# A change to a kernel

A Trainium2 kernel in raw Bass. Each change is traced through the code before it is run; then its result is given, and at the end why.

## The inputs

From the reference program:

~~~python
kernel_name = 'mk_recurrent_d1_jaxref_r8_98e8c6'
~~~

The reference program's inputs, by name, type and shape:

~~~text
L0_attn_hidden_states: float32 [8, 512, 128]
L0_attn_in_proj_w: float32 [512, 128]
L0_attn_conv_w: float32 [256, 32, 4]
L0_attn_conv_b: float32 [256]
L0_attn_ln_g: float32 [256]
L0_attn_ln_b: float32 [256]
L0_attn_fc_w: float32 [128, 256]
L0_attn_fc_b: float32 [128]
L0_attn_cproj_w: float32 [256, 128]
L0_attn_cproj_b: float32 [256]
L0_attn_out_w: float32 [128, 256]
L0_ffn_ln1_w: float32 [128]
L0_ffn_ln1_b: float32 [128]
L0_ffn_w_qkv: float32 [128, 384]
L0_ffn_w_proj: float32 [128, 128]
L0_ffn_ln2_w: float32 [128]
L0_ffn_ln2_b: float32 [128]
L0_ffn_gate_w: float32 [128, 8]
L0_ffn_gate_b: float32 [8]
L0_ffn_w1: float32 [8, 128, 512]
L0_ffn_w2: float32 [8, 512, 128]
~~~

## The kernel

This version passes the check below. Parts that the changes do not touch are left out, as marked.

~~~python
from contextlib import ExitStack
import numpy as np
import concourse.bass as bass
from concourse import mybir
F32 = mybir.dt.float32
FR = mybir.dt.float32r
BF16 = mybir.dt.bfloat16
I32 = mybir.dt.int32
U32 = mybir.dt.uint32
ALU = mybir.AluOpType
ACT = mybir.ActivationFunctionType
AX = mybir.AxisListType
P = 128
EPS = 1e-5
NB, L, D = 8, 512, 128
NT = L // P
CI = 256
NC = CI // P
TAPS = 4
H = 16
DK = D // H
HG = 4
NG = H // HG
PADL = TAPS - 1
NE = 8
HID = 512
NHC = HID // P
SCALE = float(DK) ** -0.5
ROW = 4 * D + 1
SEG = NB * L + 2 * P
TILE = 2 * P
N_TILES = NB * L // TILE + NE
BUFS = 4
PASSES = N_TILES // BUFS
NO_TOKEN = 2.0 ** 20
N_ST = H * NT
EARLY = 24
AHEAD = 38
M_TWO_BANKS = 48
C_END = 104
C_ROW = 96
FIRST = {"ident": P, "ones_pattern": HG, "ln1_w": 1, "ln1_b": 1, "w_qkv": 3 * D}
SETUP = {"conv_blk": TAPS * NC * P, "w_h": NC * D, "cproj": NC * D}
MAIN = {"w_gT": CI, "conv_b": NC, "ln_g": NC, "ln_b": NC, "fcT": NC * D, "fc_b": 1, "cproj_b": NC, "outT": NC * D,
        "w_proj": D, "ln2_w": 1, "ln2_b": 1, "gate_w": NE, "gate_b": NE, "expert_rank": NE, "segment_start": NE,
        "token_no": NT, "before": P, "tile_no": N_TILES, "tile_edges": N_TILES - NE}
HL_PRODUCTS = ((0, 0), (1, 0), (0, 1))
def fused_block(nc, ins, out):
    x, first_pack, setup_pack, main_pack, w_exp = ins
    x_v = x.rearrange("b (t p) d -> b p t d", p=P)
    out_v = out.rearrange("b (t p) d -> b p t d", p=P)
    qk_dram = nc.dram_tensor("qk_dram", [P, 4, L], F32, kind="Internal").ap()
    rows_dram = nc.dram_tensor("rows_dram", [NE * SEG + TILE, ROW], F32, kind="Internal").ap()
    out_rows = out.rearrange("b t d -> (b t) d")
    with ExitStack() as ctx:
        def sb(name, shape, dt=F32):
            return ctx.enter_context(nc.sbuf_tensor(name, shape, dt))
        def sem(name):
            return ctx.enter_context(nc.semaphore(name))
        ps = ctx.enter_context(nc.psum_tensor("ps", [P, 8, 512], F32))
        prob = sb("prob", [P, 2 * HG, NT, L])
        room = prob[:].rearrange("p a t n -> p (a t n)")
        n_setup = sum(SETUP.values())
# ... lines 64 to 73 left out
        def chunked(name):
            return loaded[name].rearrange("p (c d) -> p c d", c=NC)
        blk_sb = loaded["conv_blk"].rearrange("p (j c n) -> p j c n", j=TAPS, c=NC)
        w_h_sb, cproj_sb, fcT_sb, outT_sb = chunked("w_h"), chunked("cproj"), chunked("fcT"), chunked("outT")
# ... lines 78 to 175 left out
        def carve(shape):
# ... lines 177 to 182 left out
            if len(shape) == 3:
                got = got.rearrange("p (a b c) -> p a b c", a=shape[0], b=shape[1])
            return got
        rt = [carve([2, ROW]) for _ in range(BUFS)]
        wt = [carve([2 * HID]) for _ in range(BUFS)]
# ... lines 188 to 199 left out
        names = """parted first_loaded setup_loaded main_loaded setup_dve setup_pe setup_act w_high zeros_set ones_set
            x_loaded x_aggr x_var xp_chain x_r1 xn_part xn_ready xT_done xnT_high xnT_split xn1T_ready qk_done qk_high qk_split qk_spilled
            v_done v_ready
            gate_done tanh_ready u_ready conv_done hm_ready sq_ready sums_done srow_ready statT_done h_chain h_var_ready
            h_rs_ready diag_ready rbc_done rbc_ready z_done zr_ready zb_ready tz_ready s1_ready sT_done sT_ready
            stok_done stok_ready xrow_loaded norow_ready no_next
# ... lines 206 to 211 left out
        S = {n: sem(n) for n in names}
        rt_loaded = [sem(f"rt_loaded{r}") for r in range(BUFS)]
        wt_loaded = [sem(f"wt_loaded{r}") for r in range(BUFS)]
        out_stored = [sem(f"out_stored{r}") for r in range(BUFS)]
        stacked = [sem(f"stacked{half}") for half in range(2)]
        c_placed = [sem(f"c_placed{g}") for g in range(NG)]
        def part(eng):
            eng.sem_inc(S["parted"])
        def expert_tiles(eng, step):
            for r in range(BUFS):
                step(r, r, True, False)
            with eng.Fori(1, PASSES - 1) as n:
                for r in range(BUFS):
                    step(n * BUFS + r, r, False, False)
            for r in range(BUFS):
                step((PASSES - 1) * BUFS + r, r, False, True)
        def loads_of(i, r):
            return 16 // BUFS * (i - r) + 16
        def m_bank(i):
            if i < EARLY:
                return i % 3
            return i % 2 if i < M_TWO_BANKS else (3, 0, 1)[(i - M_TWO_BANKS) % 3]
        def e_bank(n):
            return 4 + n % 2 if n < N_ST // 2 else (4, 5, 3)[(n - N_ST // 2) % 3]
        def early(step):
            return (EARLY - NT) * step // (HG * NT - 4)
        def scored(step):
            return AHEAD + (N_ST - AHEAD) * step // (2 * HG * NT)
        def batches(eng, body):
            body(0, True, False, False, 2)
            body(1, False, True, False, 2)
            with eng.Fori(2, NB - 2) as b:
                body(b, False, False, False, 2)
            body(NB - 2, False, False, False, 1)
            body(NB - 1, False, False, True, 0)
        with nc.Block() as block:
            @block.sync
            def _(sp):
                def load_x(b, first):
                    if not first:
                        sp.wait_ge(S["xn_ready"], b)
                    sp.dma_start(x_tok[:], x_v[b]).then_inc(S["x_loaded"], 16)
                def spill_qk(b, first):
                    sp.wait_ge(S["qk_split"], 2 * b + 2)
                    sp.dma_start(qk_dram, qk_hl[:].bitcast(F32)).then_inc(S["qk_spilled"], 16)
                def stack_qk(b, half, copies):
                    groups = slice(half * NG // 2, (half + 1) * NG // 2)
                    for copy in copies:
                        q_piece, k_piece = ((0, 2), (1, 2), (0, 3))[copy]
                        rows = slice(32 * copy, 32 * copy + 32)
                        src = qk_dram[:, q_piece, :].rearrange("(g r) n -> r g n", g=NG)[:, groups, :]
# ... lines 263 to 284 left out
                def body(b, first, second, last, left):
                    if not first:
                        part(sp)
                        sp.wait_ge(S["e_done"], N_ST * b)
                    stack_qk(b, 1, range(3))
                    place_c(b, 0)
                    place_c(b, 1)
                    if left == 2:
                        load_x(b + 2, False)
                    place_c(b, 2)
                    if not first:
                        sp.wait_ge(S["scattered"], 64 * b)
                    sp.dma_start(x_row, x_v[b]).then_inc(S["xrow_loaded"], 16)
                    if not last:
                        for half in range(2):
                            sp.wait_ge(stacked[half], 240 * b + 240)
                        spill_qk(b + 1, False)
                        sp.wait_ge(S["qk_spilled"], 16 * b + 32)
                        part(sp)
                        sp.wait_ge(S["e_done"], N_ST * b + N_ST // 2)
                        stack_qk(b + 1, 0, range(2))
                    place_c(b, 3)
                    if not last:
                        stack_qk(b + 1, 0, range(2, 3))
# ... lines 309 to 316 left out
                sp.wait_ge(S["tiles_ready"], 2)
                def load_tile(i, r, start, end):
                    row_at = sp.value_load(tile_row[0:1, bass.ds(i, 1)], min_val=0, max_val=NE * SEG)
                    exp_at = sp.value_load(tile_exp[0:1, bass.ds(i, 1)], min_val=0, max_val=NE - 1)
# ... lines 321 to 329 left out
            def _(pe):
# ... lines 331 to 338 left out
                def p_xn(b):
                    pe.wait_ge(S["xn_part"], b + 1)
                    for t in range(NT):
                        last = tr(ps[:, 2, t * P:(t + 1) * P], xn[:, t, :], ident[:])
                    last.then_inc(S["xT_done"], 1)
# ... lines 344 to 349 left out
                def p_q(b):
                    pe.wait_ge(S["xn1T_ready"], b + 1)
                    mm(ps[:, 2, :], wqkv_sb[:, 0:D], xn1T[:], start=True, stop=True).then_inc(S["qk_done"], 1)
# ... lines 353 to 355 left out
                def p_v(b):
                    pe.wait_ge(S["max_done"], N_ST * b + EARLY)
                    for t in range(NT):
                        last = mm(ps[:, 2, t * D:(t + 1) * D], xn1T[:, t * P:(t + 1) * P], wqkv_sb[:, 2 * D:3 * D],
                                  start=True, stop=True, skip_group_check=True)
                    last.then_inc(S["v_done"], 1)
                def a_gate(b, c):
                    pe.wait_ge(S["xnT_split"], b + 1)
                    for n, (w, x_part) in enumerate(HL_PRODUCTS):
                        last = mm(ps[:, 4 + c, :], wg_hl[:, w, c * P:(c + 1) * P], xnT_hl[:, x_part, PADL:PADL + L],
                                  start=(n == 0), stop=(n == 2))
                    last.then_inc(S["gate_done"], 1)
                def a_tap(b, c, j):
                    for n, (w, x_part) in enumerate(HL_PRODUCTS):
                        last = mm(ps[:, 6 + c, :], wc_hl[:, w, j, c * P:(c + 1) * P], xnT_hl[:, x_part, j:j + L],
                                  start=(j == 0 and n == 0), stop=(j == TAPS - 1 and n == 2))
                    if j == TAPS - 1:
                        last.then_inc(S["conv_done"], 1)
                def a_sums(b, c):
                    if c == 0:
                        pe.wait_ge(S["hm_ready"], 2 * b + 2)
                        pe.wait_ge(S["u_ready"], 2 * b + 2)
                        pe.wait_ge(S["sq_ready"], 2 * b + 2)
                    mm(ps[0:32, 4, :], ones[:, 0:32], hm[:, c, :], start=(c == 0), stop=(c == NC - 1),
                       skip_group_check=True)
                    last = mm(ps[32:64, 4, :], ones[:, 0:32], sq[:, c, :], start=(c == 0), stop=(c == NC - 1),
                              skip_group_check=True)
                    if c == NC - 1:
                        last.then_inc(S["sums_done"], 1)
# ... lines 385 to 390 left out
                def a_z(b, c):
                    last = mm(ps[:, 6, :], fcc[:, c, :], hm[:, c, :], start=(c == 0), stop=(c == NC - 1))
                    if c == NC - 1:
                        last.then_inc(S["z_done"], 1)
# ... lines 395 to 404 left out
                def a_s_transpose(b):
# ... lines 406 to 409 left out
                    last.then_inc(S["stok_done"], 1)
                def m_tiles(b, begin, end, first=False):
                    for i in range(begin, end):
                        head, t = i // NT, i % NT
                        if i == 2:
                            pe.wait_ge(S["qk_split"], 2 * b + 2)
                        elif i > M_TWO_BANKS or (i < EARLY and not (first and i < 2)):
                            pe.wait_ge(S["max_done"], N_ST * b + i - 2)
                        elif EARLY <= i < M_TWO_BANKS:
                            pe.wait_ge(S["max_done"], N_ST * b + i - 1)
                        mm(ps[:, m_bank(i), :], q_st[0:C_ROW, head // HG, t * P:(t + 1) * P], k_one[0:C_ROW, head, :],
                           start=True, stop=True).then_inc(S["m_done"], 1)
                def c_transpose(b, g):
                    pe.wait_ge(S["negc_ready"], NG * b + g + 1)
                    for t in range(NT):
                        last = tr(ps[0:2 * HG, 7, t * P:(t + 1) * P], negc[:, g, t, :].bitcast(F32), ident[:])
                    last.then_inc(S["cT_done"], 1)
                def e_step(b, first, g, k):
                    n = g * HG * NT + k
                    if n == N_ST // 2 + 2:
                        pe.wait_ge(S["max_done"], N_ST * (b + 1))
                    elif n > N_ST // 2 + 2:
                        pe.wait_ge(S["exp_done"], N_ST * b + n - 2)
                    elif not (first and n < 2):
                        pe.wait_ge(S["exp_done"], N_ST * b + n - 1)
                    mt = k % NT
                    mm(ps[:, e_bank(n), :], k_one[0:C_END, g * HG + k // NT, mt * P:(mt + 1) * P], q_st[0:C_END, g, :],
                       start=True, stop=True).then_inc(S["e_done"], 1)
                def pv(b, g, mt):
                    if mt == 0:
                        pe.wait_ge(S["exp_done"], H * NT * b + HG * NT * (g + 1))
                        if g > 0:
                            pe.wait_ge(S["yraw_ready"], NG * b + g)
                    for j in range(HG):
                        last = mm(ps[32 * j:32 * j + 32, 6, :], v_sb[:, mt, g * HG + j, :],
                                  prob[:, (g % 2) * HG + j, mt, :], start=(mt == 0), stop=(mt == NT - 1),
                                  skip_group_check=True)
                    if mt == NT - 1:
                        last.then_inc(S["pv_done"], 1)
                def y_transpose(b, g):
                    pe.wait_ge(S["yraw_ready"], NG * b + g + 1)
                    if g > 0:
                        pe.wait_ge(S["ynorm_ready"], NG * b + g)
                    for t in range(NT):
                        last = tr(ps[:, 7, t * P:(t + 1) * P], yraw[:, t * P:(t + 1) * P], ident[:])
                    last.then_inc(S["yT_done"], 1)
                def f_y(b):
                    pe.wait_ge(S["ynorm_ready"], NG * b + NG)
                    for t in range(NT):
                        last = tr(ps[:, 2, t * P:(t + 1) * P], ytok[:, t].rearrange("p g j d -> p (g j d)"), ident[:])
                    last.then_inc(S["ytT_done"], 1)
# ... lines 461 to 466 left out
                def f_xn2(b):
                    pe.wait_ge(S["xn2_ready"], b + 1)
                    for t in range(NT):
                        last = tr(ps[:, 2, t * P:(t + 1) * P], xn2[:, t, :], ident[:])
                    last.then_inc(S["xn2T_done"], 1)
# ... lines 472 to 486 left out
                    at = 2 * NT * NE
                    for t in range(NT):
                        last = mm(ps[:, 3, at:at + NE], ones_bf[:], hot[:, t, :], start=(t == 0), stop=(t == NT - 1),
                                  skip_group_check=True)
                    last.then_inc(S["rank_done"], 1)
                pe.wait_ge(S["first_loaded"], 16)
                p_xn(0)
                p_xn1(0)
                p_q(0)
                p_k(0)
                pe.wait_ge(S["main_loaded"], 16)
                pe.wait_ge(S["setup_dve"], 3)
                for c in range(NC):
                    last = mm(ps[:, 6, 0:D], mean_w[:], fcg[:, c, :], start=(c == 0), stop=(c == NC - 1))
                last.then_inc(S["setup_pe"], 1)
                for c in range(NC):
                    mm(ps[:, 3, 0:1], fcT_sb[:, c, :], lnb_sb[:, c:c + 1], start=(c == 0), stop=(c == NC - 1))
                for c in range(NC):
                    mm(ps[:, 4, 0:1], outT_sb[:, c, :], cpb_sb[:, c:c + 1], start=(c == 0), stop=(c == NC - 1))
                for c in range(NC):
                    last = mm(ps[:, 5, 0:D], cproj_sb[:, c, :], outT_sb[:, c, :], start=(c == 0), stop=(c == NC - 1))
                last.then_inc(S["setup_pe"], 1)
                pe.wait_ge(S["setup_dve"], 10)
                pe.wait_ge(S["setup_act"], 2)
                def a_start(b):
                    m_tiles(b, 24, 25)
                    a_gate(b, 0)
                    p_v(b)
                    m_tiles(b, 25, 26)
                    y_transpose(b - 1, NG - 1)
                    a_gate(b, 1)
                    m_tiles(b, 26, 27)
                    for j, begin, end in ((0, 27, 28), (1, 28, 29), (2, 29, 29), (3, 29, 30)):
                        a_tap(b, 0, j)
                        m_tiles(b, begin, end)
                    pe.wait_ge(S["v_ready"], b + 1)
                    f_y(b - 1)
                    for j, begin, end in ((0, 30, 31), (1, 31, 31), (2, 31, 32), (3, 32, 32)):
                        a_tap(b, 1, j)
                        m_tiles(b, begin, end)
                def body(b, first, second, last, left):
                    if not first:
                        y_transpose(b - 1, NG - 2)
                        pe.wait_ge(S["exp_done"], N_ST * b)
                    if first:
                        for c in range(NC):
                            a_gate(b, c)
                        for c in range(NC):
                            for j in range(TAPS):
                                a_tap(b, c, j)
                        pe.wait_ge(stacked[0], 240)
                        m_tiles(b, 0, 32, True)
                        p_v(b)
                    else:
                        a_start(b)
                    if not first:
                        f_proj(b - 1)
                    pe.wait_ge(stacked[1], 240 * b + 240)
                    m_tiles(b, 32, 33)
                    a_sums(b, 0)
                    m_tiles(b, 33, 34)
                    a_sums(b, 1)
                    m_tiles(b, 34, 35)
                    c_transpose(b, 0)
                    a_z(b, 0)
                    a_stat_transpose(b)
                    m_tiles(b, 35, 36)
                    a_z(b, 1)
                    m_tiles(b, 36, AHEAD)
                    pe.wait_ge(S["h_var_ready"], b + 1)
                    pe.wait_ge(S["srow_ready"], b + 1)
                    for g in range(NG):
                        pe.wait_ge(c_placed[g], 16 * b + 16)
                        for k in range(HG * NT):
                            e_step(b, first, g, k)
                            if g < 2:
                                begin, end = scored(g * HG * NT + k), scored(g * HG * NT + k + 1)
                                if begin <= M_TWO_BANKS < end and not first:
                                    pe.wait_ge(S["base_ready"], b + 1)
                                m_tiles(b, begin, end)
                            if g == 1 and k == 9:
                                pe.wait_ge(S["stok_ready"], b + 1)
                            if g == 1 and k > 8 and k % 2:
                                pv(b, 0, (k - 9) // 2)
                            if g > 1 and k % 4 == 3:
                                pv(b, g - 1, k // 4)
                            if (g, k) == (0, 2):
                                pe.wait_ge(S["crow_ready"], NG * b + 1)
                                a_rbc(b)
                            if (g, k) == (0, 0) and not first:
                                f_xn2(b - 1)
                            if (g, k) == (0, 3) and not first:
                                pe.wait_ge(S["x2_ready"], b)
                                r_logits(b - 1)
                            if (g, k) == (0, 9) and not first:
                                r_ranks(b - 1)
                            if (g, k) == (0, 6):
                                pe.wait_ge(S["rbc_ready"], b + 1)
                                c_transpose(b, 1)
                            if (g, k) == (0, 10):
                                pe.wait_ge(S["crow_ready"], NG * b + 2)
                            if (g, k) in ((0, 10), (0, 11), (0, 12)):
                                a_out(b, k - 10)
                            if (g, k) == (0, 15):
                                a_s_transpose(b)
                            if (g, k) == (1, 4):
                                c_transpose(b, 2)
                            if (g, k) == (2, 3):
                                pe.wait_ge(S["crow_ready"], NG * b + 3)
                                c_transpose(b, 3)
                            if not last:
                                if (g, k) == (0, 13):
                                    if not first:
                                        pe.wait_ge(S["x3T_ready"], b)
                                    p_xn(b + 1)
                                if (g, k) == (1, 1):
                                    p_xn1(b + 1)
                                if (g, k) == (1, 4):
                                    p_q(b + 1)
                                if (g, k) == (1, 8):
                                    p_k(b + 1)
                            if g > 1 and k == 8:
                                if g == 2:
                                    pe.wait_ge(S["crow_ready"], NG * b + NG)
                                y_transpose(b, g - 2)
                            if g == 3 and k >= 4 and not last:
                                if k == 4:
                                    pe.wait_ge(stacked[0], 240 * b + 480)
                                m_tiles(b + 1, early(k - 4), early(k - 3))
                    for mt in range(NT):
                        pv(b, NG - 1, mt)
                        if not last:
                            m_tiles(b + 1, early(12) + mt, early(12) + mt + 1)
                batches(pe, body)
                y_transpose(NB - 1, NG - 2)
                y_transpose(NB - 1, NG - 1)
                f_y(NB - 1)
                f_proj(NB - 1)
                f_xn2(NB - 1)
                r_logits(NB - 1)
                r_ranks(NB - 1)
                def e_transpose(i, r, start):
                    q = r % 2
                    pe.wait_ge(rt_loaded[r], loads_of(i, r))
                    if not (start and r < 2):
                        pe.wait_ge(S["x3s_ready"], i - 1)
                    for h in range(2):
                        last = tr(ps[:, q, h * P:(h + 1) * P], rt[r][:, h, 0:D], ident[:])
                    last.then_inc(S["et_done"], 1)
                def e_hidden(i, r, start):
                    pe.wait_ge(wt_loaded[r], loads_of(i, r))
                    pe.wait_ge(S["x3s_ready"], i + 1)
                    for k in range(NHC):
                        if k % 2 == 0 and not (start and r == 0):
                            pe.wait_ge(S["hid_ready"], 2 * i + k // 2 - 1)
                        last = mm(ps[:, 2 + k // 2, (k % 2) * TILE:(k % 2 + 1) * TILE], wt[r][:, k * P:(k + 1) * P],
                                  x3s[r % 2], start=True, stop=True, skip_group_check=True)
                        if k % 2:
# ... lines 645 to 654 left out
                def e_back(i, r, start):
# ... lines 656 to 661 left out
                    last.then_inc(S["yt_done"], 1)
                def tile(i, r, start, end):
                    e_hidden(i, r, start)
                    if not (start and r == 0):
                        e_back(i - 1, (r - 1) % BUFS, start)
                    if not (end and r == BUFS - 1):
                        e_transpose(i + 1, (r + 1) % BUFS, start and r + 1 < BUFS)
                    e_second(i, r, start)
# ... lines 670 to 674 left out
            def _(act):
                A = nc.scalar.activation
# ... lines 677 to 680 left out
                def p_xT(b, first):
                    act.wait_ge(S["xT_done"], 2 * b + 1)
                    if not first:
                        act.wait_ge(S["conv_done"], 2 * b)
                    A(xnT_hl[:, 0, PADL:PADL + L], ps[:, 2, :], ACT.Copy).then_inc(S["xnT_high"], 1)
                def p_x1T(b, first):
                    act.wait_ge(S["xT_done"], 2 * b + 2)
                    if not first:
                        act.wait_ge(S["v_done"], b)
                    A(xn1T[:], ps[:, 2, :], ACT.Identity, bias=ln1b_sb[:], scale=ln1w_sb[:]).then_inc(S["xn1T_ready"], 1)
                def p_v(b, first):
                    act.wait_ge(S["v_done"], b + 1)
                    if first:
                        act.wait_ge(S["ones_set"], 4)
                    else:
                        act.wait_ge(S["pv_done"], NG * b)
                    for t in range(NT):
                        last = A(v_sb[:, t, :, 0:DK], ps[:, 2, t * D:(t + 1) * D].rearrange("p (h d) -> p h d", h=H),
                                 ACT.Copy)
                    last.then_inc(S["v_ready"], 1)
# ... lines 701 to 714 left out
                def y_copy(b, g, first):
# ... lines 716 to 718 left out
                    A(yraw[:], ps[:, 6, :], ACT.Copy).then_inc(S["yraw_ready"], 1)
                def c_row(b, first, g):
                    act.wait_ge(S["cT_done"], NG * b + g + 1)
                    if g > 0:
                        act.wait_ge(c_placed[g - 1], 16 * b + 16)
                    elif not first:
                        act.wait_ge(c_placed[NG - 1], 16 * b)
                    A(crow[:], ps[0:2 * HG, 7, :], ACT.Copy).then_inc(S["crow_ready"], 1)
# ... lines 727 to 738 left out
                def s_copy(b, first):
                    act.wait_ge(S["stok_done"], b + 1)
                    if not first:
                        act.wait_ge(S["scattered"], 64 * b)
                    A(s_tok, ps[:, 6, :].rearrange("p (t d) -> p t d", t=NT), ACT.Copy).then_inc(S["stok_ready"], 1)
                def f_yTs(b, first):
                    act.wait_ge(S["ytT_done"], b + 1)
                    if not first:
                        act.wait_ge(S["proj_done"], b)
                    A(yTs[:], ps[:, 2, :], ACT.Copy).then_inc(S["yTs_ready"], 1)
                def f_x3T(b, first):
                    act.wait_ge(S["xn2T_done"], b + 1)
                    if not first:
                        act.wait_ge(S["lg_done"], b)
                    A(x3T[:], ps[:, 2, :], ACT.Identity, bias=ln2b_sb[:], scale=ln2w_sb[:]).then_inc(S["x3T_ready"], 1)
                def body(b, first, second, last, left):
                    for c in range(NC):
                        act.wait_ge(S["gate_done"], 2 * b + c + 1)
                        if not first:
                            act.wait_ge(S["u_ready"], 2 * b)
                            act.wait_ge(S["sums_done"], b)
                        A(th[:, c, :], ps[:, 4 + c, :], ACT.Tanh, scale=0.5).then_inc(S["tanh_ready"], 1)
                    p_v(b, first)
                    if not first:
                        f_yTs(b - 1, second)
                    for c in range(NC):
                        act.wait_ge(S["hm_ready"], 2 * b + c + 1)
                        act.wait_ge(S["u_ready"], 2 * b + 2)
                        if not first:
                            act.wait_ge(S["sums_done"], b)
                        A(sq[:, c, :], hm[:, c, :], ACT.Square).then_inc(S["sq_ready"], 1)
                    act.wait_ge(S["sums_done"], b + 1)
                    if not first:
                        act.wait_ge(S["statT_done"], b)
                    A(srow[:], ps[0:64, 4, :], ACT.Copy).then_inc(S["srow_ready"], 1)
                    c_row(b, first, 0)
                    act.wait_ge(S["xn_ready"], b + 1)
                    if not first:
                        act.wait_ge(S["x2_ready"], b)
                    A(xres[:].rearrange("p t d -> p (t d)"), xn[:].rearrange("p t d -> p (t d)"),
                      ACT.Copy).then_inc(S["xres_ready"], 1)
                    for g in range(NG):
                        for k in range(HG * NT):
                            exp_step(b, first, g, k)
                            if (g, k) == (0, 0) and not first:
                                f_x3T(b - 1, second)
                            if (g, k) == (0, 2):
                                act.wait_ge(S["rbc_done"], b + 1)
                                if not first:
                                    act.wait_ge(S["zr_ready"], b)
                                A(rbc[:], ps[:, 7, :], ACT.Copy).then_inc(S["rbc_ready"], 1)
                            if (g, k) == (0, 6):
                                s_tanh(b, first)
                            if (g, k) in ((0, 7), (1, 5), (2, 4)):
                                c_row(b, first, g + 1)
                            if (g, k) == (0, 13):
                                s_bias_add(b, first)
                            if (g, k) == (0, 14) and not last:
                                p_xT(b + 1, False)
                            if (g, k) == (1, 2) and not last:
                                p_x1T(b + 1, False)
                            if (g, k) == (1, 7):
                                s_copy(b, first)
                            if g > 0 and k == HG * NT - 1:
                                y_copy(b, g - 1, first)
                    y_copy(b, NG - 1, first)
                batches(act, body)
                f_yTs(NB - 1, False)
                f_x3T(NB - 1, False)
                act.preload_act_table(ACT.Gelu_apprx_tanh)
                def x3_scale(i, r, start):
                    act.wait_ge(S["et_done"], i + 1)
                    if not (start and r < 2):
                        act.wait_ge(S["hid_done"], 2 * (i - 1))
                    A(x3s[r % 2], ps[:, r % 2, 0:TILE], ACT.Identity, bias=ln2b_sb[:], scale=ln2w_sb[:])\
                        .then_inc(S["x3s_ready"], 1)
                def gelu(i, r, start):
                    for half in range(2):
                        act.wait_ge(S["hid_done"], 2 * i + half + 1)
                        if half == 0 and not (start and r == 0):
                            act.wait_ge(S["ye_done"], i)
                        A(hT[:, 2 * half:2 * half + 2, :], ps[:, 2 + half, :].rearrange("p (k n) -> p k n", k=2),
                          ACT.Gelu_apprx_tanh).then_inc(S["hid_ready"], 1)
                def y_out(i, r, start):
                    act.wait_ge(S["ye_done"], i + 1)
# ... lines 824 to 826 left out
                def tanh_half(i, r, start):
# ... lines 828 to 830 left out
                    A(te, fe, ACT.Tanh, scale=0.5).then_inc(S["te_ready"], 1)
                def tile(i, r, start, end):
                    gelu(i, r, start)
                    if not (end and r == BUFS - 1):
                        x3_scale(i + 1, (r + 1) % BUFS, start and r + 1 < BUFS)
                    if not (start and r == 0):
# ... lines 837 to 842 left out
            def _(pool):
                G = nc.gpsimd
# ... lines 845 to 890 left out
                def body(b, first, second, last, left):
                    if not first:
                        f_rstd(b - 1, second)
                    pool.wait_ge(S["h_var_ready"], b + 1)
                    if not first:
                        pool.wait_ge(S["diag_ready"], b)
                    G.tensor_tensor(h_rs[:], h_ve[:], neg_half[:], ALU.pow).then_inc(S["h_rs_ready"], 1)
                    pool.wait_ge(S["h_rs_ready"], b + 1)
                    if not first:
                        pool.wait_ge(S["rbc_done"], b)
                    G.tensor_tensor(diag[:], ident[:].rearrange("p (o n) -> p o n", o=1).to_broadcast([P, NT, P]),
                                    h_rs[:].rearrange("p (t o) -> p t o", o=1).to_broadcast([P, NT, P]),
                                    ALU.mult).then_inc(S["diag_ready"], 1)
                    pool.wait_ge(S["zr_ready"], b + 1)
                    if not first:
                        pool.wait_ge(S["s1_ready"], b)
                        part(pool)
                    G.tensor_scalar(zb[:], zr[:], fc_bias[:, 0:1], None, ALU.add).then_inc(S["zb_ready"], 1)
                    if not first:
                        number_rows(b - 1, second)
                        scatter_rows(b - 1)
                    if left == 2:
                        p_rstd(b + 2, False)
# ... lines 914 to 918 left out
                scatter_rows(NB - 1)
                def weigh_store(i, r, start, end):
                    pool.wait_ge(S["ge_ready"], i + 1)
                    if not (start and r == 0):
# ... lines 923 to 935 left out
            def _(dve):
                V = nc.vector
# ... lines 938 to 948 left out
                def k_patterns(g):
                    return V.tensor_copy(k_one[:, g * HG:(g + 1) * HG, :],
                                         pat_sb[:].rearrange("p (j o) -> p j o", o=1).to_broadcast([P, HG, L]))
                def p_stats(b, first):
                    dve.wait_ge(S["x_loaded"], 16 * b + 16)
                    if not first:
                        dve.wait_ge(S["xn_ready"], b)
                    for t in range(NT):
                        last = V.bn_stats(x_st[:, t, :], x_tok[:, t, :])
                    last.then_inc(S["x_aggr"], 1)
                    dve.wait_ge(S["x_aggr"], 2 * b + 1)
                    part(dve)
                    for t in range(NT):
                        last = V.bn_aggr(x_mv[:, t, :], x_st[:, t, :])
                    last.then_inc(S["x_aggr"], 1)
                    dve.wait_ge(S["x_aggr"], 2 * b + 2)
                    V.tensor_scalar(x_ve[:], x_mv[:, :, 1], EPS, None, ALU.add).then_inc(S["x_var"], 1)
# ... lines 966 to 1031 left out
                p_stats(1, False)
                def reduce_max(b, first, begin, end):
                    for i in range(begin, end):
                        head, t = i // NT, i % NT
                        dve.wait_ge(S["m_done"], N_ST * b + i + 1)
                        if i == 0 and not first:
                            dve.wait_ge(S["negc_ready"], NG * b)
                        V.tensor_reduce(mx[:, head // HG, t, head % HG:head % HG + 1], ps[:, m_bank(i), :], AX.X,
                                        ALU.max).then_inc(S["max_done"], 1)
                def split_max(b, first, g):
                    dve.wait_ge(S["max_done"], N_ST * b + 16 * (g + 1))
                    if not first:
                        dve.wait_ge(S["cT_done"], NG * b)
                    V.tensor_scalar(negc[:, g, :, 0:HG], mx[:, g, :, :], -1.0, None, ALU.mult).then_inc(S["negh_ready"], 1)
                    dve.wait_ge(S["negh_ready"], NG * b + g + 1)
                    V.scalar_tensor_tensor(negc[:, g, :, HG:2 * HG], mx[:, g, :, :], -1.0,
                                           negc[:, g, :, 0:HG].bitcast(F32), ALU.mult, ALU.subtract)\
                        .then_inc(S["negc_ready"], 1)
                def y_norm(b, first, g):
                    dve.wait_ge(S["yT_done"], NG * b + g + 1)
                    if not (first and g == 0):
                        dve.wait_ge(S["ynorm_ready"], NG * b + g)
                    if g == 0 and not first:
                        dve.wait_ge(S["ytT_done"], b)
                    yv = ps[:, 7, :].rearrange("p (t j r) -> p t j r", t=NT, j=HG)
                    V.reciprocal(rden[:], yv[:, :, :, DK]).then_inc(S["rden_ready"], 1)
                    dve.wait_ge(S["rden_ready"], NG * b + g + 1)
                    V.tensor_tensor(ytok[:, :, g, :, :], yv[:, :, :, 0:DK],
                                    rden[:].rearrange("p t (j o) -> p t j o", o=1).to_broadcast([P, NT, HG, DK]),
                                    ALU.mult).then_inc(S["ynorm_ready"], 1)
# ... lines 1062 to 1089 left out
                def a_u(b, first, c):
                    dve.wait_ge(S["tanh_ready"], 2 * b + c + 1)
                    if not first:
                        dve.wait_ge(S["hm_ready"], 2 * b)
                    V.scalar_tensor_tensor(u[:, c, :], th[:, c, :], 1.0, ps[:, 4 + c, :], ALU.add,
                                           ALU.mult).then_inc(S["u_ready"], 1)
                def a_hm(b, first, c):
                    dve.wait_ge(S["conv_done"], 2 * b + c + 1)
                    dve.wait_ge(S["u_ready"], 2 * b + c + 1)
                    if not first:
                        dve.wait_ge(S["sT_done"], b)
                        dve.wait_ge(S["sq_ready"], 2 * b)
                    V.scalar_tensor_tensor(hm[:, c, :], ps[:, 6 + c, :], half_cb[:, c:c + 1], u[:, c, :], ALU.add,
                                           ALU.mult).then_inc(S["hm_ready"], 1)
                def body(b, first, second, last, left):
                    chain = 3 * b
                    if first:
                        for c in range(NC):
                            a_u(b, first, c)
                        for c in range(NC):
                            a_hm(b, first, c)
                        reduce_max(b, first, 0, 16)
                        split_max(b, first, 0)
                        reduce_max(b, first, 16, 32)
                    else:
                        split_max(b, first, 0)
                        y_norm(b - 1, second, NG - 2)
                        reduce_max(b, first, 24, 25)
                        a_u(b, first, 0)
                        reduce_max(b, first, 25, 26)
                        y_norm(b - 1, second, NG - 1)
                        a_u(b, first, 1)
                        reduce_max(b, first, 26, 29)
                        a_hm(b, first, 0)
                        reduce_max(b, first, 29, 32)
                        a_hm(b, first, 1)
                    split_max(b, first, 1)
                    reduce_max(b, first, 32, 33)
                    if not first:
                        f_stats(b - 1, second)
                    reduce_max(b, first, 33, 35)
                    dve.wait_ge(S["statT_done"], b + 1)
                    if not first:
                        dve.wait_ge(S["h_rs_ready"], b)
                    sums = ps[:, 5, 0:4 * 64].rearrange("p (t r) -> p t r", t=NT)
                    V.tensor_scalar(h_mean[:], sums[:, :, 0], 1.0 / CI, None, ALU.mult).then_inc(S["h_chain"], 1)
                    dve.wait_ge(S["h_chain"], chain + 1)
                    V.tensor_tensor(h_msq[:], h_mean[:], h_mean[:], ALU.mult).then_inc(S["h_chain"], 1)
                    dve.wait_ge(S["h_chain"], chain + 2)
                    V.scalar_tensor_tensor(h_var[:], sums[:, :, 32], 1.0 / CI, h_msq[:], ALU.mult,
                                           ALU.subtract).then_inc(S["h_chain"], 1)
                    dve.wait_ge(S["h_chain"], chain + 3)
                    V.tensor_scalar(h_ve[:], h_var[:], 0.0, EPS, ALU.max, ALU.add).then_inc(S["h_var_ready"], 1)
                    if not first:
                        f_xn2(b - 1, second)
                    reduce_max(b, first, 35, 41)
                    dve.wait_ge(S["z_done"], b + 1)
                    dve.wait_ge(S["rbc_ready"], b + 1)
                    if not first:
                        dve.wait_ge(S["zb_ready"], b)
                    V.tensor_tensor(zr[:], ps[:, 6, :], rbc[:], ALU.mult).then_inc(S["zr_ready"], 1)
                    reduce_max(b, first, 41, 43)
                    if not first:
                        r_first(b - 1, second)
                    reduce_max(b, first, 43, 45)
                    dve.wait_ge(S["tz_ready"], b + 1)
                    dve.wait_ge(S["zb_ready"], b + 1)
                    if not first:
                        dve.wait_ge(S["sT_done"], b)
                    V.scalar_tensor_tensor(s1[:], tz[:], 1.0, zb[:], ALU.add, ALU.mult).then_inc(S["s1_ready"], 1)
                    reduce_max(b, first, 45, 46)
                    if not first:
                        r_place(b - 1, second)
                    reduce_max(b, first, 46, 47)
                    if not last:
                        p_xn(b + 1, False)
                    reduce_max(b, first, 47, 48)
                    split_max(b, first, 2)
                    if not last:
                        p_xn1(b + 1)
                    reduce_max(b, first, 48, 51)
                    if not last:
                        x_split(b + 1, False)
                    reduce_max(b, first, 51, 55)
                    if not last:
                        p_split(b + 1, False, 0)
                    reduce_max(b, first, 55, 59)
                    if not last:
                        p_split(b + 1, False, 1)
                    reduce_max(b, first, 59, N_ST)
                    split_max(b, first, 3)
                    if left == 2:
                        p_stats(b + 2, False)
                    y_norm(b, first, 0)
                    if not last:
                        reduce_max(b + 1, False, 0, early(4))
                    y_norm(b, first, 1)
                    if not last:
                        reduce_max(b + 1, False, early(4), EARLY)
                def step(ins, name, count):
                    ins.then_inc(S[name], 1)
                    dve.wait_ge(S[name], count)
                def wide(a):
                    return a.rearrange("p (t o) -> p t o", o=1).to_broadcast([P, NT, NE])
                def over_tiles(a):
                    return a.rearrange("p (o e) -> p o e", o=1).to_broadcast([P, NT, NE])
                def r_first(b, first):
                    c = 7 * b
                    dve.wait_ge(S["lg_done"], b + 1)
                    step(V.tensor_tensor(lg[:], ps[:, 3, 0:NT * NE].rearrange("p (t e) -> p t e", t=NT),
                                         over_tiles(gb_sb[:]), ALU.add), "r_chain", c + 1)
                    step(V.tensor_reduce(lg_top[:], lg[:], AX.X, ALU.max), "r_chain", c + 2)
                    step(V.tensor_tensor(lg_eq[:], lg[:], wide(lg_top[:]), ALU.is_equal), "r_chain", c + 3)
                    step(V.tensor_tensor(lg_sc[:], lg_eq[:], over_tiles(erank_sb[:]), ALU.mult), "r_chain", c + 4)
                    step(V.tensor_reduce(lg_first[:], lg_sc[:], AX.X, ALU.max), "r_chain", c + 5)
                    if not first:
                        dve.wait_ge(S["rank_done"], b)
                    V.tensor_tensor(hot[:], lg_sc[:], wide(lg_first[:]), ALU.is_equal).then_inc(S["hot_ready"], 1)
                def r_place(b, first):
                    c = 7 * b
                    ranks = ps[:, 3, NT * NE:2 * NT * NE]
                    totals = ps[:, 3, 2 * NT * NE:(2 * NT + 1) * NE]
                    dve.wait_ge(S["hot_ready"], b + 1)
                    dve.wait_ge(S["rank_done"], b + 1)
# ... lines 1214 to 1234 left out
                V.tensor_copy(pad_row[:], base[:]).then_inc(S["pad_row_ready"], 1)
                step(V.tensor_tensor(count[:], base[:], seg_sb[:], ALU.subtract), "tile_chain", 1)
                step(V.tensor_tensor(over, count[:].rearrange("p (e o) -> p e o", o=1).to_broadcast([P, NE, N_TILES - NE]),
                                     edge_sb[:].rearrange("p (o k) -> p o k", o=1).to_broadcast([P, NE, N_TILES - NE]),
                                     ALU.is_gt), "tile_chain", 2)
                step(V.tensor_reduce(tiles[:], over, AX.X, ALU.add), "tile_chain", 3)
                step(V.tensor_tensor_scan(upto[:], tiles[:], zeros8[:], 0.0, ALU.add, ALU.add), "tile_chain", 4)
                step(V.tensor_tensor(past, tno_sb[:].rearrange("p (i o) -> p i o", o=1).to_broadcast([P, N_TILES, NE]),
                                     upto[:].rearrange("p (o e) -> p o e", o=1).to_broadcast([P, N_TILES, NE]), ALU.is_ge), "tile_chain", 5)
                step(V.tensor_reduce(t_exp[:], past, AX.X, ALU.add), "tile_chain", 6)
                step(V.tensor_tensor(past_n, past,
                                     tiles[:].rearrange("p (o e) -> p o e", o=1).to_broadcast([P, N_TILES, NE]), ALU.mult), "tile_chain", 7)
                step(V.tensor_reduce(t_off[:], past_n, AX.X, ALU.add), "tile_chain", 8)
                step(V.tensor_tensor(t_row[:], tno_sb[:], t_off[:], ALU.subtract), "tile_chain", 9)
                step(V.tensor_scalar(t_row2[:], t_row[:], float(TILE), None, ALU.mult), "tile_chain", 10)
                step(V.scalar_tensor_tensor(t_row[:], t_exp[:], float(SEG), t_row2[:], ALU.mult, ALU.add), "tile_chain", 11)
                V.tensor_scalar(tile_row[:], t_row[:], float(NE * SEG), None, ALU.min).then_inc(S["tiles_ready"], 1)
                V.tensor_scalar(tile_exp[:], t_exp[:], float(NE - 1), None, ALU.min).then_inc(S["tiles_ready"], 1)
                def combine(i, r, start, end):
                    dve.wait_ge(S["yt_done"], i + 1)
                    dve.wait_ge(rt_loaded[r], loads_of(i, r))
# ... lines 1256 to 1271 left out
def kernel(L0_attn_hidden_states, L0_attn_in_proj_w, L0_attn_conv_w, L0_attn_conv_b, L0_attn_ln_g, L0_attn_ln_b,
# ... lines 1273 to 1277 left out
    def chunks(a):
        a = np.asarray(a)
        return np.ascontiguousarray(np.moveaxis(a.reshape(-1, P, *a.shape[1:]), 0, 1))
    in_proj = np.asarray(L0_attn_in_proj_w)
    conv_w = np.asarray(L0_attn_conv_w)
# ... lines 1283 to 1334 left out
    ins = [nc.dram_tensor(f"{n}_dram", a.shape, mybir.dt.from_np(a.dtype), kind="ExternalInput").ap()
           for n, a in arrays.items()]
    out = nc.dram_tensor("out_dram", (NB, L, D), F32, kind="ExternalOutput").ap()
    fused_block(nc, ins, out)
    got = run_bass_kernel_spmd(nc, [{f"{n}_dram": a for n, a in arrays.items()}], core_ids=[0])
    return got.results[0]["out_dram"]
~~~

## The check

Each version is built for the chip and then run in the instruction-level simulator with its race detector on. The run must end, and the outputs must be finite and agree with the reference within bounds. A version can fail by a data race, a semaphore race, a deadlock, NaN or inf, wrong values, a read of memory that it has not written, or a refusal by the build. The simulator fills memory that was never written with NaN and refuses most reads of bytes that still belong to an earlier tile. The race detector takes semaphore waits and drains, with what follows from them, as order. Queue order serves between TensorE's matmuls and transposes, except in the row-tile case below; on another engine it does not order a compute instruction's write after an earlier compute instruction's read, whatever the distance. It also counts as data races, when nothing orders them, two engines on one PSUM bank and 32-partition quadrant, reads included; two matmuls from different row tiles of one tiling mode into one bank and quadrant; and two Pool instructions in which different Q7 cores both read or both write the same 16 partitions, the cores being counted from each operand's start partition. A wait on an engine's compute instruction covers its earlier compute instructions. Most reads of SBUF or PSUM bytes last written under another tensor's name are refused, padding included.

## Change 1, to the kernel above

~~~diff
--- before.py
+++ after.py
@@ -34,7 +34,8 @@
 PASSES = N_TILES // BUFS
 NO_TOKEN = 2.0 ** 20
 N_ST = H * NT
-EARLY = 24
+EARLY = 23
+NEXT_AT = 0
 AHEAD = 38
 M_TWO_BANKS = 48
 C_END = 104
@@ -234,7 +235,9 @@
         def e_bank(n):
             return 4 + n % 2 if n < N_ST // 2 else (4, 5, 3)[(n - N_ST // 2) % 3]
         def early(step):
-            return (EARLY - NT) * step // (HG * NT - 4)
+            return (EARLY - NT) * (step - NEXT_AT) // (HG * NT - NEXT_AT)
+        def started(step):
+            return EARLY + (N_ST // 2 - EARLY) * step // 8
         def scored(step):
             return AHEAD + (N_ST - AHEAD) * step // (2 * HG * NT)
         def batches(eng, body):
@@ -509,21 +512,23 @@
                 pe.wait_ge(S["setup_dve"], 10)
                 pe.wait_ge(S["setup_act"], 2)
                 def a_start(b):
-                    m_tiles(b, 24, 25)
+                    def scores(begin, end):
+                        m_tiles(b, started(begin), started(end))
+                    scores(0, 1)
                     a_gate(b, 0)
                     p_v(b)
-                    m_tiles(b, 25, 26)
+                    scores(1, 2)
                     y_transpose(b - 1, NG - 1)
                     a_gate(b, 1)
-                    m_tiles(b, 26, 27)
-                    for j, begin, end in ((0, 27, 28), (1, 28, 29), (2, 29, 29), (3, 29, 30)):
+                    scores(2, 3)
+                    for j, begin, end in ((0, 3, 4), (1, 4, 5), (2, 5, 5), (3, 5, 6)):
                         a_tap(b, 0, j)
-                        m_tiles(b, begin, end)
+                        scores(begin, end)
                     pe.wait_ge(S["v_ready"], b + 1)
                     f_y(b - 1)
-                    for j, begin, end in ((0, 30, 31), (1, 31, 31), (2, 31, 32), (3, 32, 32)):
+                    for j, begin, end in ((0, 6, 7), (1, 7, 7), (2, 7, 8), (3, 8, 8)):
                         a_tap(b, 1, j)
-                        m_tiles(b, begin, end)
+                        scores(begin, end)
                 def body(b, first, second, last, left):
                     if not first:
                         y_transpose(b - 1, NG - 2)
@@ -609,14 +614,14 @@
                                 if g == 2:
                                     pe.wait_ge(S["crow_ready"], NG * b + NG)
                                 y_transpose(b, g - 2)
-                            if g == 3 and k >= 4 and not last:
-                                if k == 4:
+                            if g == 3 and k >= NEXT_AT and not last:
+                                if k == NEXT_AT:
                                     pe.wait_ge(stacked[0], 240 * b + 480)
-                                m_tiles(b + 1, early(k - 4), early(k - 3))
+                                m_tiles(b + 1, early(k), early(k + 1))
                     for mt in range(NT):
                         pv(b, NG - 1, mt)
                         if not last:
-                            m_tiles(b + 1, early(12) + mt, early(12) + mt + 1)
+                            m_tiles(b + 1, EARLY - NT + mt, EARLY - NT + mt + 1)
                 batches(pe, body)
                 y_transpose(NB - 1, NG - 2)
                 y_transpose(NB - 1, NG - 1)
@@ -1114,14 +1119,14 @@
                     else:
                         split_max(b, first, 0)
                         y_norm(b - 1, second, NG - 2)
-                        reduce_max(b, first, 24, 25)
+                        reduce_max(b, first, EARLY, started(1))
                         a_u(b, first, 0)
-                        reduce_max(b, first, 25, 26)
+                        reduce_max(b, first, started(1), started(2))
                         y_norm(b - 1, second, NG - 1)
                         a_u(b, first, 1)
-                        reduce_max(b, first, 26, 29)
+                        reduce_max(b, first, started(2), started(5))
                         a_hm(b, first, 0)
-                        reduce_max(b, first, 29, 32)
+                        reduce_max(b, first, started(5), started(8))
                         a_hm(b, first, 1)
                     split_max(b, first, 1)
                     reduce_max(b, first, 32, 33)
@@ -1182,10 +1187,10 @@
                         p_stats(b + 2, False)
                     y_norm(b, first, 0)
                     if not last:
-                        reduce_max(b + 1, False, 0, early(4))
+                        reduce_max(b + 1, False, 0, early(8))
                     y_norm(b, first, 1)
                     if not last:
-                        reduce_max(b + 1, False, early(4), EARLY)
+                        reduce_max(b + 1, False, early(8), EARLY)
                 def step(ins, name, count):
                     ins.then_inc(S[name], 1)
                     dve.wait_ge(S[name], count)
~~~

### Trace

1. The hunks, in diff order.
   - Constants: `EARLY` 24 to 23, new `NEXT_AT = 0`. This touches `m_bank`, the waits in `m_tiles`, and `p_v`'s wait on `max_done`.
   - `early(step)` becomes `19*step//16`; new `started(step)` is `23 + 9*step//8`.
   - `a_start`: score tiles are spread through `started`, on PE, with semaphores `m_done` and `max_done`.
   - Group 3 of the PE body: next batch's tiles begin at k = 0, with the `stacked[0]` wait moved there; the tail loop issues `EARLY - NT + mt`.
   - DVE body start: `reduce_max` ranges follow `started`.
   - DVE body end: the split point becomes `early(8)`.

2. Index coverage.
   `early(0)=0`, `early(8)=9`, `early(15)=17`, `early(16)=19`. Group 3 therefore issues tiles 0..18 of b+1, and the tail loop issues 19, 20, 21, 22. `started(0..8)` is 23, 24, 25, 26, 27, 28, 29, 30, 32.
   In `a_start` the scores calls give 23, 24, 25, 26, 27, none, 28, 29, none, 30 and 31, none. All 64 tiles appear once, in order.
   On DVE: 0..8, 9..22, then 23, 24, 25..27, 28..31, then 32 onward. `m_done` and `max_done` still rise by 64 a batch, so the counts agree.

3. Does starting at (g,k) = (3,0) meet PSUM banks still in use?
   Tile 0 of b+1 goes to bank 0 and waits for `max_done >= 64(b+1) - 2`, so tile 61 is reduced; `m_bank(61) = (3,0,1)[13%3] = 0`. Tile 62 is in bank 1, and tile 1 waits for 64(b+1)-1, which covers it. Tile 63 is in bank 3, reused by `e_step` only after the full `max_done` wait at n = 34. Tile 2 goes to bank 2 after `qk_split >= 2(b+1)+2`. That count is the same as before; the body of `p_split` is left out.
   Group 3's `e_bank` values are 4, 5, 3 and `pv` uses bank 6, so neither meets banks 0..2.

4. Does the earlier `stacked[0]` wait close a cycle?
   SP issues `stack_qk(b+1, 0, range(2, 3))` after `place_c(b, 3)`. PE has already passed `c_placed[3]` before k = 0 of group 3. The other copies need `e_done >= 64b + 32`, reached at the end of group 1. The printed lines leave SP nothing to wait for that PE still owes. The stacked-row DMA lines are partly left out. Tiles 0..22 use heads 0..5, groups 0 and 1, which are half 0 of the stacked operands, so the range is right.

5. DVE and PE order at the tail.
   DVE reduces tiles 0..8 between `y_norm(b,0)` and `y_norm(b,1)`. PE issues those by k = 7 (`early(8) = 9`), and `y_transpose(b,1)` comes at k = 8 before tile 9. DVE gets all it waits for. PE's tile 22 needs `max_done` up to 20, which the second range supplies after `y_norm(b,1)`. No cycle.
   In `a_start`, DVE reduces 23 before `a_u(0)` and 24 before `y_norm(NG-1)`; PE issues 23, gate 0, `p_v`, 24, `y_transpose`. `p_v` waits for 64b+23, already supplied. Before `a_hm(0)` DVE needs tiles to 27, issued by `scores(4,5)`, then `conv_done` from tap 3, with only tile 27's wait (26) between. That also runs through.

6. Does `p_v` still have bank 2 to itself?
   Bank 2 holds early tiles with i%3 == 2, the last being tile 20. The wait for 23 reductions covers it, and later tiles below 48 use banks 0 and 1. Closed by `pe.wait_ge(S["max_done"], N_ST * b + EARLY)`.

7. The handover from three banks to two at `EARLY`.
   The lines are `if i < EARLY: return i % 3` and `return i % 2 if i < M_TWO_BANKS`. Banks near the seam are:
   - tile 20: bank 2
   - tile 21: bank 0
   - tile 22: bank 22%3 = 1
   - tile 23: bank 23%2 = 1
   - tile 24: bank 0
   - tile 25: bank 1

   With `EARLY` at 24, tile 23 was in bank 2, tile 24 in bank 0 (last held by 21) and tile 25 in bank 1 (last held by 22). Now 22 and 23 are adjacent tiles in one bank.

8. Does the wait before tile 23 cover the read of tile 22?
   Tile 23 takes the branch `elif EARLY <= i < M_TWO_BANKS: pe.wait_ge(S["max_done"], N_ST * b + i - 1)`. The value is 64b + 22, which proves tiles 0..21 reduced. The reduction of tile 22 raises the count to 64b + 23, one more than is waited for. Tile 24 waits for 23, one tile too late.

9. Can another wait supply the missing order?
   In batch 0 PE runs `m_tiles(b, 0, 32, True)` without a break, so only the `max_done` wait stands between matmuls 22 and 23. DVE runs `reduce_max(b, first, 16, 32)`: it waits for `m_done >= 23` and reads all 512 columns of `ps[:, 1, :]`, while matmul 23 writes `ps[:, 1, :]` with `start=True` once the count is 22. Both can start right after matmul 22. Nothing on either side orders the pair, so this is a write after read and two engines in one bank and quadrants. The Trainium skill's page on PSUM calls for guarding by bank and quadrant, since the chip does not arbitrate there.
   For b >= 1, `exp_done >= 64b` and `y_transpose(b-1, NG-2)` precede tile 23. The latter waits for `ynorm_ready` of group 1, which DVE issues before reducing tiles 9..22, so it does not cover tile 22 either.

10. Weighing.
   Coverage, bank reuse at batch start, and progress all hold. The seam at tile 23 lacks one count of `max_done` in batch 0, independent of timing, and the detector judges by order. Wrong maxima could follow, but the unordered access comes first. The forecast is a data race on PSUM bank 1 between matmul 23 and the `tensor_reduce` of tile 22.

Verdict before the run: it fails with a data race (chance of passing: 3 in 100).

### Result

The version failed with a data race.

~~~text
PsumBankConflict: PSUM bank conflict (core 0): PE WRITE(ps) and the earlier DVE READ(ps) both use PSUM bank 1, partitions 0-31, and nothing orders them: the earlier instruction is DVE instruction #86 and engine PE is only synchronized with DVE instructions through #85.
Prior Instruction I-5959 : DVE TensorReduce wait:S[m_done]>=23 out=[dt.float32@mx_set+25:[[64, 128], [1, 1]]] in=[dt.float32@ps_set+512:[[4096, 128], [1, 512]]] op=AluOpType.max axis=AxisListType.X  update:S[max_done]++1
Current Instruction I-980 :  PE Matmult wait:S[max_done]>=22 out=[dt.float32@ps_set+512:[[4096, 128], [1, 512]]] in=[dt.float32r@k_one_set+2560:[[8192, 96], [1, 512]], dt.float32r@q_st_set+896:[[2048, 96], [1, 128]]] start_tensor_calc=True stop_tensor_calc=True tile_size=(128, 128) tile_position=(0, 0)  update:S[m_done]++1
~~~

## Trying a fix

Steps 7 to 9 found this fault: I-980 is matmul 23, waiting for `max_done>=22`, and I-5959 is tile 22's reduction, both on PSUM bank 1. `EARLY = 23` set it off. A repair must make tile 23 wait for 23; changing the bank cycle instead would shift the later seams at 48 and 64.

~~~diff
--- before.py
+++ after.py
@@ -420,5 +420,5 @@
                             pe.wait_ge(S["max_done"], N_ST * b + i - 2)
                         elif EARLY <= i < M_TWO_BANKS:
-                            pe.wait_ge(S["max_done"], N_ST * b + i - 1)
+                            pe.wait_ge(S["max_done"], N_ST * b + (i if i == EARLY else i - 1))
                         mm(ps[:, m_bank(i), :], q_st[0:C_ROW, head // HG, t * P:(t + 1) * P], k_one[0:C_ROW, head, :],
                            start=True, stop=True).then_inc(S["m_done"], 1)
~~~

Tile 23 now waits for 64b + 23, which only the reduction of tile 22 supplies. Tile 24 reuses bank 0 after tile 21, and tile 25 reuses bank 1 after tile 23, both covered by the old count. DVE reduces tile 22 without needing matmul 23, so no cycle arises. The remaining risk is a fault in the earlier start of group 3 or in left-out lines, which the first race could have hidden. Chance of passing: 90 in 100.

The patched version passed the check.

The run confirms that waiting for the count of tile 22 before matmul 23 removes the conflict, and that the whole of change 1 otherwise passes; the patched version was not run on a chip. The patch cures the fault and keeps every hunk. It gives up only the chance for matmul 23 to start before tile 22 is reduced, an overlap that one bank does not allow. No other printed seam needs mending. The wait was not the only possible kind of repair, and a changed cycle need not reach both later seams. Flipping the parity of `i % 2` would put tile 23 in bank 0, whose last tile, 21, the old count covers, and would leave the seam at 64 alone. It would break the seam at 48: tile 47 would be in bank 0, and tile 49, also in bank 0, waits for only 47 reductions, tiles 0 to 46.

## Why change 1 failed

The deciding rule is in the message and in the Trainium skill's PSUM page: two engines on one bank and quadrant need an order. The chip does not arbitrate; an overlap raises `PSUM_COLLISION` and can corrupt the data, so the results on a chip can be wrong. Before the change, tile 23 used bank 2, last held by tile 20, and waited for 21 reductions. That count covered its reader.

The trace in hindsight. The forecast was right, and by the real cause. Steps 7 and 8 decided it, and step 9 named the very pair in the message, in batch 0. Step 3 rested in part on the left-out `p_split`, and step 4 on left-out stacking lines. The patched version keeps `EARLY = 23`, `NEXT_AT = 0`, the moved `stacked[0]` wait and the `early(8)` split, so its pass supports steps 3 to 5 in the simulator. The race at b >= 1, also in step 9, was not reached by the failing run; the patched wait covers those batches too.

To carry over. When a change moves a tile at which a PSUM rotation changes its banks, list the banks on both sides of the seam. Check that each bank's first write after the seam is ordered after the last reader of that bank, by its own wait count or by another wait.
